# A change to a kernel

A Trainium2 kernel in Tile. Each change is traced through the code before it is run; then its result is given, and at the end why.

## The inputs

From the reference program:

~~~python
kernel_name = 'mk_flamingo_gated_d1_seqx_r8_0289f3'
~~~

The reference program's inputs, by name, type and shape:

~~~text
x: float32 [32, 64, 512]
ctx_4096: float32 [32, 64, 512]
fside_Bx32xSxS2_0: float32 [32, 32, 64, 64]
mask_BxSxS2_bk0: bool [32, 64, 64]
g_xattn: float32 [1]
g_ffn: float32 [1]
L0_xattn_Wq: float32 [512, 4096]
L0_xattn_Wk: float32 [512, 4096]
L0_xattn_Wv: float32 [512, 4096]
L0_xattn_Wo: float32 [4096, 512]
L0_ffn_weight: float32 [512, 512]
L0_ffn_bias: float32 [512]
L0_ffn_lora_A: float32 [3, 16, 512]
L0_ffn_lora_B: float32 [3, 512, 16]
L0_ffn_lora_start_indices: int32 [4]
~~~

## The kernel

This version passes the check below. Lines that stand in the diff are not repeated here, as marked.

~~~python
import math
from contextlib import ExitStack
import concourse.bass as bass
import concourse.tile as tile
from concourse import mybir
from concourse.masks import make_identity
from concourse._compat import with_exitstack
F32 = mybir.dt.float32
F32R = mybir.dt.float32r
I32 = mybir.dt.int32
U8 = mybir.dt.uint8
AF = mybir.ActivationFunctionType
ALU = mybir.AluOpType
AX = mybir.AxisListType
P = 128
D = 512
KT = D // P
H = 32
S = 64
NB = 32
NPH = 2
# ... lines 22 to 66 stand in the diff
        nc.vector.bn_stats(stats, xt)
        nc.vector.bn_aggr(mv, stats)
    def ln_rstd(mv, nm, eng=None):
        eng = eng or nc.vector
        n = mv.shape[1]
        v = st.tile([P, n], F32, tag="v", name=f"v{nm}")
        eng.tensor_scalar(v, mv[:, :, 1], EPS, None, ALU.add)
        y = st.tile([P, n], F32, tag="y", name=f"y{nm}", bufs=3)
        eng.tensor_scalar(y.bitcast(I32), v.bitcast(I32), -0.5, float(0x5F3759DF), ALU.mult, ALU.add)
        eng.tensor_scalar(v, v, -0.5, None, ALU.mult)
        a = st.tile([P, n], F32, tag="a", name=f"a{nm}")
        for it in range(3):
            eng.tensor_tensor(a, y, y, ALU.mult)
# ... lines 80 to 300 stand in the diff
    nc.vector.tensor_scalar(pj4, pi, 4, 3, ALU.logical_shift_right, ALU.bitwise_and)
    target = const.tile([P, 1], F32, name="target")
    nc.vector.tensor_copy(target, pj4)
    nc.vector.tensor_scalar(target, target, 2.0, None, ALU.add)
    lastrow = const.tile([P, 1], F32, name="lastrow")
    nc.vector.tensor_copy(lastrow, pi)
    nc.vector.tensor_scalar(lastrow, lastrow, float(P - 1), None, ALU.is_equal)
    sti = const.tile([P, 4], I32, name="sti")
    nc.sync.dma_start(out=sti, in_=starts.partition_broadcast(P))
    stf = const.tile([P, 4], F32, name="stf")
    nc.vector.tensor_copy(stf, sti)
    bi = const.tile([P, NB], I32, name="bi")
    nc.gpsimd.iota(bi, pattern=[[1, NB]], base=0, channel_multiplier=0)
    bf = const.tile([P, NB], F32, name="bf")
    nc.vector.tensor_copy(bf, bi)
    cnt = const.tile([P, NB], F32, name="cnt")
    nc.vector.tensor_scalar(cnt, bf, stf[:, 0:1], None, ALU.is_ge)
    for j in range(1, 4):
# ... lines 319 to 482 stand in the diff
    import numpy as np
    import concourse.bacc as bacc
    from concourse.bass_utils import run_bass_kernel_spmd
# ... lines 486 to 491 stand in the diff
        "bias": C(A(fside_Bx32xSxS2_0).reshape(NPH, NT, 2, H, S, S).transpose(0, 3, 2, 4, 1, 5)
                  .reshape(NPH, H, P, NT * S)),
# ... lines 494 to 503 stand in the diff
        "lb": C(A(L0_ffn_lora_B).transpose(0, 2, 1).reshape(NL * R, D)),
        "starts": A(L0_ffn_lora_start_indices),
    }
    nc = bacc.Bacc("TRN2", target_bir_lowering=False, num_devices=1)
    args = [nc.dram_tensor(n, a.shape, mybir.dt.from_np(a.dtype), kind="ExternalInput").ap()
            for n, a in arrays.items()]
    args.append(nc.dram_tensor("out", (ntok // P, P, D), F32, kind="ExternalOutput").ap())
    with tile.TileContext(nc) as tc:
        flamingo_block(tc, *args)
    r = run_bass_kernel_spmd(nc, [arrays], core_ids=[0])
    return r.results[0]["out"].reshape(NB, S, D)
~~~

## The check

Each version is built for the chip and then run in the instruction-level simulator with its race detector on. The run must end, and the outputs must be finite and agree with the reference within bounds. A version can fail by a data race, a semaphore race, a deadlock, NaN or inf, wrong values, a read of memory that it has not written, or a refusal by the build. The simulator fills memory that was never written with NaN and refuses most reads of bytes that still belong to an earlier tile. Tile gives a tile its slot at its first write; tiles of one tag take their slots in the order in which the code first writes them, while other ready work may be reordered; a deadlock over slots is found when the kernel is built. The race detector takes semaphore waits and drains, with what follows from them, as order. Queue order serves between TensorE's matmuls and transposes, except in the row-tile case below; on another engine it does not order a compute instruction's write after an earlier compute instruction's read, whatever the distance. It also counts as data races, when nothing orders them, two engines on one PSUM bank and 32-partition quadrant, reads included; two matmuls from different row tiles of one tiling mode into one bank and quadrant; and two Pool instructions in which different Q7 cores both read or both write the same 16 partitions, the cores being counted from each operand's start partition. A wait on an engine's compute instruction covers its earlier compute instructions. Most reads of SBUF or PSUM bytes last written under another tensor's name are refused, padding included.

## Change 1, to the kernel above

~~~diff
--- before.py
+++ after.py
@@ -22,45 +22,49 @@
 TP = NB * S // NPH
 NCH = TP // 512
 NT = TP // P
-GV = 4
-GO = 2
+NPR = H // 2
+NG = H // 8
 R = 16
 NL = 3
 EPS = 1e-5
 BIG = 1e30
-NRAW = 8
 SCALE = 1.0 / math.sqrt(128.0)
+X_TAGS = [f"x{i}" for i in range(7)]
+Y_TAGS = [f"y{i}" for i in range(7)] + ["z0", "z1"]
+ORDER = ("p1", "p6", "p5", "p2", "p7", "p3", "p4")
 @with_exitstack
 def flamingo_block(ctx: ExitStack, tc: tile.TileContext, x, ctxT, bias, mask, gx, gf,
                    wq, wk, wv, wo, wffn, bffn, la, lb, starts, out):
     nc = tc.nc
     PS = bass.MemoryType.PSUM
     const = ctx.enter_context(tc.tile_pool(name="const", bufs=1))
-    acts = ctx.enter_context(tc.tile_pool(name="acts", bufs=1))
-    raws = ctx.enter_context(tc.tile_pool(name="raws", bufs=NRAW))
-    wpool = ctx.enter_context(tc.tile_pool(name="w", bufs=2))
-    wvp = ctx.enter_context(tc.tile_pool(name="wv", bufs=1))
-    att = ctx.enter_context(tc.tile_pool(name="att", bufs=1))
-    sm = ctx.enter_context(tc.tile_pool(name="sm", bufs=2))
+    slot = ctx.enter_context(tc.tile_pool(name="slot", bufs=1))
+    wbp = ctx.enter_context(tc.tile_pool(name="wb", bufs=10))
+    rwp = ctx.enter_context(tc.tile_pool(name="rw", bufs=1))
+    kqp = ctx.enter_context(tc.tile_pool(name="kq", bufs=2))
+    rows = ctx.enter_context(tc.tile_pool(name="rows", bufs=3))
     st = ctx.enter_context(tc.tile_pool(name="st", bufs=2))
     dram = ctx.enter_context(tc.tile_pool(name="dram", bufs=1, space=bass.MemoryType.DRAM))
-    pj = ctx.enter_context(tc.tile_pool(name="pj", bufs=4, space=PS))
-    pss = ctx.enter_context(tc.tile_pool(name="pss", bufs=2, space=PS))
-    psv = ctx.enter_context(tc.tile_pool(name="psv", bufs=2, space=PS))
+    psp = ctx.enter_context(tc.tile_pool(name="ps", bufs=8, space=PS))
     ident = const.tile([P, P], F32, name="ident")
     make_identity(nc, ident)
-    pt = const.tile([P, NT, P], F32, name="pt")
-    nc.gpsimd.memset(pt, 0.0)
     x1d = dram.tile([NT * P, D], F32, name="x1d")
-    def split(raw, hi, lo, lo_eng=None):
+    kd = [[dram.tile([P, 2, TP], F32, name=f"kd{p}_{n}") for n in range(NPR)] for p in range(NPH)]
+    vd = [[dram.tile([P, NT, 512], F32, name=f"vd{p}_{g}") for g in range(2 * NG)] for p in range(NPH)]
+    def big(tag, shape, dt, name):
+        return slot.tile(shape, dt, tag=tag, name=name)
+    def psum(name, shape=(P, 512)):
+        return psp.tile(list(shape), F32, tag="ps", name=name)
+    def split(raw, hi, lo, eng):
         nc.scalar.copy(hi, raw)
-        (lo_eng or nc.gpsimd).tensor_tensor(lo, raw, hi.bitcast(F32), ALU.subtract)
+        eng.tensor_tensor(lo, raw, hi.bitcast(F32), ALU.subtract)
     def mm3(ps, terms, start=True, stop=True):
         n = len(terms)
         i = 0
         for (ah, al), (bh, bl) in terms:
             for a, b in ((ah, bh), (ah, bl), (al, bh)):
-                nc.tensor.matmul(ps, a, b, start=start and i == 0, stop=stop and i == 3 * n - 1)
+                nc.tensor.matmul(ps, a, b, start=start and i == 0, stop=stop and i == 3 * n - 1,
+                                 skip_group_check=True)
                 i += 1
     def ln_moments(xt, mv, nm):
         stats = st.tile([P, 6], F32, tag="stats", name=f"stats{nm}")
@@ -80,221 +84,151 @@
             eng.tensor_tensor(a, a, v, ALU.mult)
             eng.tensor_scalar(a, a, 1.5, None, ALU.add)
             eng.tensor_tensor(y, y, a, ALU.mult)
-        return mv, y
-    def ln_stats(tiles, nm):
-        mv = st.tile([P, len(tiles), 2], F32, tag="mv", name=f"mv{nm}", bufs=3)
-        for t, xt in enumerate(tiles):
-            ln_moments(xt, mv[:, t, :], f"{nm}_{t}")
-        return ln_rstd(mv, nm)
-    def ln_apply(xt, stats, t, nm, keep=False):
-        mv, y = stats
-        xn = st.tile([P, D], F32, tag="xn", name=f"xn{nm}") if keep else xt
+        return y
+    def ln_apply(xn, xt, mv, y, t):
         nc.vector.tensor_scalar(xn, xt, mv[:, t, 0:1], y[:, t:t + 1], ALU.subtract, ALU.mult)
-        return xn
-    def transpose_split(xn, hi, lo, t, nm):
-        ps = pj.tile([P, KT, P], F32, tag="pj", name=f"tp{nm}")
+    def transposes(xn, nm):
+        ps = psum(f"tp{nm}", (P, KT, P))
         for kt in range(KT):
             nc.tensor.transpose(ps[:, kt, :], xn[:, kt * P:(kt + 1) * P], ident)
-        h = hi[:, :, t * P:(t + 1) * P]
-        nc.scalar.copy(h, ps)
-        nc.vector.tensor_tensor(lo[:, :, t * P:(t + 1) * P], ps, h.bitcast(F32), ALU.subtract)
-    def act_chunk(kind, c, nm):
-        hi = acts.tile([P, KT, 512], F32R, tag=f"{kind}h{c}", name=f"{kind}h{c}_{nm}")
-        lo = acts.tile([P, KT, 512], F32R, tag=f"{kind}l{c}", name=f"{kind}l{c}_{nm}")
-        return hi, lo
-    def load_row(src, nm):
-        xt = raws.tile([P, D], F32, tag="raw", name=nm)
-        nc.sync.dma_start(out=xt, in_=src)
-        return xt
-    def ctx_chunk(p, c, eng=None):
-        hi, lo = act_chunk("c", c, f"p{p}")
-        for kt in range(KT):
-            split(load_row(ctxT[p * NCH + c, kt], f"craw{p}_{c}_{kt}"), hi[:, kt, :], lo[:, kt, :], eng)
-        return hi, lo
-    def x_stats(p, c, tiles=None):
-        return ln_stats(tiles or [load_row(x[p * NT + c * 4 + t], f"xs{p}_{c}_{t}") for t in range(4)], f"x{p}_{c}")
-    def x_tile(p, stats, xs, t, tiles=None):
-        tt = p * NT + t
-        xt = tiles[t] if tiles else load_row(x[tt], f"xt{tt}")
-        xn = ln_apply(xt, stats[t // 4], t % 4, f"a{tt}")
-        transpose_split(xn, xs[t // 4][0], xs[t // 4][1], t % 4, f"a{tt}")
-    raw_of = {}
-    def fetch(key, src):
-        raw_of[key] = load_row(src, "raw" + "_".join(map(str, key)))
-    def fetch_step(n):
-        for key, src in plan(n):
-            fetch(key, src)
-    def plan(n):
-        h = n % H
-        todo = [(("wk", n), wk[h]), (("wq", n), wq[h])]
-        if n % 2 == 1:
-            todo += [(("wo", n - 1), wo[h - 1]), (("wo", n), wo[h])]
-        g = n // GV + 1
-        if g < NPH * H // GV or n % GV == 0:
-            for kt in {0: range(4) if n == 0 else (), 1: (0,), 2: (1, 2), 3: (3,)}[n % GV]:
-                gg = g if n else 0
-                todo.append((("wv", gg, kt), wv[gg % (H // GV), kt]))
-        return todo
-    wt = {}
-    def prep(key, eng=None):
-        raw = raw_of.pop(key)
-        kind = key[0]
-        nm = "_".join(map(str, key))
-        if kind == "wv":
-            if key[2] == 0:
-                wt[("wv", key[1])] = (wvp.tile([P, KT, 512], F32R, tag="wvh", name=f"{nm}h"),
-                                      wvp.tile([P, KT, 512], F32R, tag="wvl", name=f"{nm}l"))
-            hi, lo = wt[("wv", key[1])]
-            split(raw, hi[:, key[2], :], lo[:, key[2], :], eng)
-            return
-        shape = [P, 512] if kind == "wo" else [P, KT, P]
-        hi = wpool.tile(shape, F32R, tag=kind + "h", name=f"{nm}h")
-        lo = wpool.tile(shape, F32R, tag=kind + "l", name=f"{nm}l")
-        split(raw if kind == "wo" else raw.rearrange("p (k f) -> p k f", k=KT), hi, lo, eng)
-        wt[key] = hi, lo
-    def prep_step(n):
-        for key, src in plan(n):
-            prep(key)
+        return ps
+    def halves(nm):
+        return [rows.tile([P, 512], F32, tag="row", name=f"{nm}{kt}") for kt in range(2)]
+    def act_blocks(f, tags, nm, order=ORDER):
+        b11, b21, b12, b22 = [[f[j][:, 2 * i + kt, :] for kt in range(2)] for j in range(2) for i in range(2)]
+        out = {}
+        cnt = [0]
+        def make(q, raw):
+            t = big(tags[ORDER.index(q)], [P, 2, 2, 512], F32R, f"{nm}{q}")
+            for kt in range(2):
+                cnt[0] += 1
+                split(raw[kt], t[:, 0, kt], t[:, 1, kt], nc.gpsimd if cnt[0] % 3 == 0 else nc.vector)
+            out[q] = [(t[:, 0, kt], t[:, 1, kt]) for kt in range(2)]
+        def sub(o, a, b):
+            for kt in range(2):
+                nc.vector.tensor_tensor(o[kt], a[kt], b[kt], ALU.subtract)
+        t2 = None
+        raw = {"p1": b11, "p2": b21, "p3": b22, "p5": b11, "p7": b12, "p4": b21}
+        for q in order:
+            if q == "p6":
+                sub(b11, b12, b11)
+                sub(b12, b22, b12)
+                raw["p6"] = t2 = halves(f"{nm}t2_")
+                sub(t2, b22, b11)
+            if q == "p4":
+                sub(b21, b21, t2)
+            make(q, raw[q])
+        return out
+    def weight_blocks(raw, tile_of, nm, vec, lo_eng):
+        a11, a12, a21, a22 = raw
+        k = len(a11)
+        n = a11[0].shape[1] * k // 2
+        s2 = halves(f"{nm}s2_") if k == 2 else [rows.tile([P, 2 * n], F32, tag="row", name=f"{nm}s2")]
+        out = {}
+        def make(q, r):
+            t = tile_of(q, f"{nm}{q}")
+            for i in range(k):
+                w = 2 * n // k
+                split(r[i], t[:, 0, i * w:(i + 1) * w], t[:, 1, i * w:(i + 1) * w], lo_eng)
+            out[q] = [(t[:, 0, kt * n:(kt + 1) * n], t[:, 1, kt * n:(kt + 1) * n]) for kt in range(2)]
+        def op(o, a, b, f):
+            for i in range(k):
+                vec.tensor_tensor(o[i], a[i], b[i], f)
+        make("p1", a11)
+        op(a11, a11, a21, ALU.subtract)
+        op(s2, a22, a11, ALU.subtract)
+        make("p6", s2)
+        op(a21, a21, a22, ALU.add)
+        make("p5", a21)
+        make("p2", a12)
+        make("p7", a11)
+        op(a12, a12, s2, ALU.subtract)
+        make("p3", a12)
+        make("p4", a22)
+        return out
+    raw_of, wt = {}, {}
+    def fetch(kind, n, tag):
+        raw = rwp.tile([P, 4 * 256], F32, tag=tag, name=f"raw{kind}{n}")
+        nc.sync.dma_start(out=raw, in_={"k": wk, "q": wq, "o": wo}[kind][n % NPR])
+        raw_of[kind, n] = raw
+    def prep(kind, n):
+        raw = raw_of.pop((kind, n))
+        wt[kind, n] = weight_blocks(
+            [[raw[:, i * 256:(i + 1) * 256]] for i in range(4)],
+            lambda q, nm: wbp.tile([P, 2, 256], F32R, tag="wb", name=nm), f"w{kind}{n}", nc.vector, nc.gpsimd)
+    def fetch_v(p, g, raw):
+        for i in range(4):
+            nc.sync.dma_start(out=raw[i], in_=wv[g, i])
+        raw_of["v", p, g] = raw
+    def prep_v(p, g, rot):
+        wt["v", p, g] = weight_blocks(
+            [[r[:, i * 512:(i + 1) * 512] for i in range(2)] for r in raw_of.pop(("v", p, g))],
+            lambda q, nm: big(rot[(7 * g + ORDER.index(q)) % 9], [P, 2, 1024], F32R, nm),
+            f"wv{p}_{g}", nc.vector, nc.gpsimd)
+    def product(ps, q, w, a, sl, first):
+        if sl is None:
+            terms = [(w[q][kt], a[q][kt]) for kt in range(2)]
+        else:
+            terms = [(tuple(b[:, sl] for b in a[q][kt]), w[q][kt]) for kt in range(2)]
+        mm3(ps, terms, start=first)
+    def unit(w, a, sl, dst, nm, carry=(), last=()):
+        def add(o, i, ps):
+            nc.vector.tensor_tensor(o, ps, i, ALU.add)
+        px = psum(f"px{nm}")
+        product(px, "p1", w, a, sl, True)
+        nc.scalar.copy(dst[1, 0], px)
+        for f in carry:
+            f()
+        py = psum(f"py{nm}")
+        product(py, "p6", w, a, sl, True)
+        add(dst[0, 1], dst[1, 0], py)
+        pz = psum(f"pz{nm}")
+        product(pz, "p5", w, a, sl, True)
+        add(dst[1, 1], dst[1, 0], pz)
+        product(px, "p2", w, a, sl, False)
+        nc.scalar.copy(dst[0, 0], px)
+        product(py, "p7", w, a, sl, False)
+        add(dst[1, 1], dst[1, 1], py)
+        product(pz, "p3", w, a, sl, False)
+        add(dst[0, 1], dst[0, 1], pz)
+        for f in last:
+            f()
+        def end():
+            product(py, "p4", w, a, sl, False)
+            add(dst[1, 0], dst[1, 0], py)
+        return end
+    def k_dst(kt):
+        return {(i, j): kt[:, i, j * 512:(j + 1) * 512] for i in range(2) for j in range(2)}
     def load_mask(p):
         m8 = st.tile([P, 512], U8, tag="m8", name=f"m8{p}", bufs=1)
         nc.sync.dma_start(out=m8, in_=mask[p])
-        mf = raws.tile([P, NT, S], F32, tag="raw", name=f"mf{p}")
+        mf = rows.tile([P, NT, S], F32, tag="row", name=f"mf{p}")
         nc.vector.tensor_copy(mf.rearrange("p a b -> p (a b)"), m8)
         rv = const.tile([P, NT], F32, tag=f"rv{p}", name=f"rv{p}")
         nc.vector.tensor_reduce(rv, mf, AX.X, ALU.max)
+        nc.vector.tensor_scalar(rv, rv, tg["x"], None, ALU.mult)
         madd = const.tile([P, NT, S], F32, tag="madd", name=f"madd{p}")
         nc.vector.tensor_scalar(madd, mf, -1.0, BIG, ALU.add, ALU.mult)
         return madd, rv
-    def proj_T(w, xs, dst, nm, chunks=range(NCH)):
-        for c in chunks:
-            ps = pj.tile([P, 512], F32, tag="pj", name=f"p{nm}_{c}")
-            mm3(ps, [((w[0][:, kt, :], w[1][:, kt, :]), (xs[c][0][:, kt, :], xs[c][1][:, kt, :]))
-                     for kt in range(KT)])
-            nc.scalar.copy(dst[:, c * 512:(c + 1) * 512], ps)
-    def v_tile(w, cs, t, nm):
-        hi, lo = cs[t // 4]
-        sl = slice((t % 4) * P, (t % 4 + 1) * P)
-        ps = pj.tile([P, 512], F32, tag="pj", name=f"pv{nm}_{t}")
-        mm3(ps, [((hi[:, kt, sl], lo[:, kt, sl]), (w[0][:, kt, :], w[1][:, kt, :])) for kt in range(KT)])
-        return ps
-    def v_out(ps, t, nm):
-        vt = att.tile([P, 512], F32, tag=f"v{t}", name=f"v{nm}_{t}")
-        nc.scalar.copy(vt, ps)
-        return vt
-    def v_tiles(w, cs, ts, nm):
-        return [v_out(v_tile(w, cs, t, nm), t, nm) for t in ts]
-    def scores(qT, kT, nm):
-        ps = pss.tile([P, NT, S], F32, tag="pss", name=f"ps{nm}")
-        for t in range(NT):
-            for b in range(2):
-                tok = slice(t * P + b * S, t * P + (b + 1) * S)
-                nc.tensor.matmul(ps[b * S:(b + 1) * S, t, :], qT[:, tok], kT[:, tok], start=True, stop=True)
-        return ps
-    def load_bias(p, h, madd, nm):
-        braw = sm.tile([P, NT, S], F32, tag="braw", name=f"braw{nm}")
-        nc.sync.dma_start(out=braw.rearrange("p a b -> p (a b)"), in_=bias[p, h])
-        nc.gpsimd.tensor_tensor(braw, braw, madd, ALU.add)
-        return braw
-    def softmax(ps, braw, rv, pt, nm):
-        s = sm.tile([P, NT, S], F32, tag="s", name=f"s{nm}", bufs=1)
-        nc.vector.scalar_tensor_tensor(s, ps, SCALE, braw, ALU.mult, ALU.add)
-        mx = st.tile([P, NT], F32, tag="mx", name=f"mx{nm}")
-        nc.vector.tensor_reduce(mx, s, AX.X, ALU.max)
-        nc.vector.tensor_tensor(s, s, mx.unsqueeze(2).to_broadcast([P, NT, S]), ALU.subtract)
-        e = sm.tile([P, NT, S], F32, tag="e", name=f"e{nm}")
-        nc.scalar.activation(e, s, AF.Exp)
-        sums = st.tile([P, NT], F32, tag="sums", name=f"sums{nm}")
-        nc.vector.tensor_reduce(sums, e, AX.X, ALU.add)
-        r = st.tile([P, NT], F32, tag="r", name=f"r{nm}")
-        nc.vector.reciprocal(r, sums)
-        nc.vector.tensor_tensor(r, r, rv, ALU.mult)
-        nc.vector.tensor_tensor(e, e, r.unsqueeze(2).to_broadcast([P, NT, S]), ALU.mult)
-        for b in range(2):
-            for qi in range(2):
-                for ki in range(2):
-                    src = slice(b * 64 + qi * 32, b * 64 + qi * 32 + 32)
-                    dst = slice(b * 64 + ki * 32, b * 64 + ki * 32 + 32)
-                    nc.vector.transpose(pt[dst, :, src.start:src.stop], e[src, :, ki * 32:(ki + 1) * 32])
-    def pv(vs, hg, pt, nm):
-        hi = att.tile([P, TP], F32R, tag=f"ch", name=f"ch{nm}", bufs=2)
-        lo = att.tile([P, TP], F32R, tag=f"cl", name=f"cl{nm}", bufs=2)
-        for c in range(NCH):
-            ps = psv.tile([P, 512], F32, tag="psv", name=f"po{nm}_{c}")
-            for i in range(4):
-                t = c * 4 + i
-                nc.tensor.matmul(ps[:, i * P:(i + 1) * P], vs[t][:, hg * P:(hg + 1) * P], pt[:, t, :],
-                                 start=True, stop=True)
-            sl = slice(c * 512, (c + 1) * 512)
-            nc.scalar.copy(hi[:, sl], ps)
-            nc.vector.tensor_tensor(lo[:, sl], ps, hi[:, sl].bitcast(F32), ALU.subtract)
-        return hi, lo
-    acc = {}
-    def oproj(p, cs, ws, h, t, nm):
-        ps = pj.tile([P, 512], F32, tag="pj", name=f"pa{nm}_{t}")
-        sl = slice(t * P, (t + 1) * P)
-        mm3(ps, [((c[0][:, sl], c[1][:, sl]), w) for c, w in zip(cs, ws)])
-        if h == GO - 1:
-            acc[t] = att.tile([P, 512], F32, tag=f"acc{t}", name=f"acc{p}_{t}")
-            nc.vector.tensor_copy(acc[t], ps)
-        elif h < H - 1:
-            nc.vector.tensor_tensor(acc[t], ps, acc[t], ALU.add)
-        else:
-            nc.vector.scalar_tensor_tensor(acc[t], ps, tg["x"], acc[t], ALU.mult, ALU.add)
     mv2 = const.tile([P, NPH * NT, 2], F32, name="mv2")
-    def residual(p):
-        for t in range(NT):
-            xt = load_row(x[p * NT + t], f"xr{p}_{t}")
-            nc.vector.scalar_tensor_tensor(acc[t], acc[t], tg["x"], xt, ALU.mult, ALU.add)
-    pend = []
-    def o_pair():
-        if len(pend) < GO:
-            return
-        p, h = pend[-1][1:]
-        ws = [wt[("wo", p * H + h - 1)], wt[("wo", p * H + h)]]
-        for t in range(NT):
-            oproj(p, [q[0] for q in pend], ws, h, t, f"{p}_{h}")
-            if h == H - 1:
-                if p < NPH - 1:
-                    nc.sync.dma_start(out=x1d[t * P:(t + 1) * P, :], in_=acc[t])
-                if p == NPH - 1:
-                    ln_moments(acc[t], mv2[:, p * NT + t, :], f"r{p}_{t}")
-                    if t % 4 == 3:
-                        ffn_rstd(p * NCH + t // 4)
-        if h == H - 1 and p < NPH - 1:
-            for t in range(NT):
-                ln_moments(acc[t], mv2[:, p * NT + t, :], f"r{p}_{t}")
-        if h == H - 1 - GO:
-            residual(p)
-        pend.clear()
-    def pv_of(prev):
-        p, h, vs = prev
-        pend.append((pv(vs, h % GV, pt, f"{p}_{h}"), p, h))
-    NS = NPH * H
-    def qk_tiles(n):
-        return (att.tile([P, TP], F32, tag="kT", name=f"kT{n}"), att.tile([P, TP], F32, tag="qT", name=f"qT{n}"))
-    fetch(("wk", 0), wk[0])
-    prep(("wk", 0), nc.vector)
-    cs = [ctx_chunk(0, 0, nc.vector)]
-    for kt in range(KT):
-        fetch(("wv", 0, kt), wv[0, kt])
-    for kt in range(KT):
-        prep(("wv", 0, kt), nc.vector)
-    cs.append(ctx_chunk(0, 1))
-    x0 = []
-    for t in range(NT):
-        xt = att.tile([P, 512], F32, tag=f"acc{t}", name=f"x0_{t}")
-        nc.sync.dma_start(out=xt, in_=x[t])
-        x0.append(xt)
-    fetch(("wq", 0), wq[0])
-    prep(("wq", 0))
-    stats = [x_stats(0, c, x0[c * 4:(c + 1) * 4]) for c in range(NCH)]
     tg = {}
+    fetch("k", 0, "r0")
+    f = [big("f0", [P, KT, 512], F32, "c0_0"), big("f1", [P, KT, 512], F32, "c0_1")]
+    def load_ctx(p, f):
+        for j in range(2):
+            for kt in range(KT):
+                nc.sync.dma_start(out=f[j][:, kt, :], in_=ctxT[p * NCH + j, kt])
+    load_ctx(0, f)
+    fetch("k", 1, "r1")
     for nm, src in (("x", gx), ("f", gf)):
         raw = const.tile([P, 1], F32, name=f"g{nm}r")
         nc.sync.dma_start(out=raw, in_=src.partition_broadcast(P))
         t = const.tile([P, 1], F32, name=f"g{nm}t")
         nc.scalar.activation(t, raw, AF.Tanh)
         tg[nm] = t
+    prep("k", 0)
+    xc = act_blocks(f, X_TAGS, "c0", ("p1", "p2", "p6", "p5", "p7", "p3", "p4"))
+    prep("k", 1)
     pi = const.tile([P, 1], I32, name="pi")
     nc.gpsimd.iota(pi, pattern=[[0, 1]], base=0, channel_multiplier=1)
     pj4 = const.tile([P, 1], I32, name="pj4")
@@ -319,164 +253,313 @@
         nc.vector.scalar_tensor_tensor(cnt, bf, stf[:, j:j + 1], cnt, ALU.is_ge, ALU.add)
     amask = const.tile([P, NB], F32, name="amask")
     nc.vector.tensor_scalar(amask, cnt, target, lastrow, ALU.is_equal, ALU.add)
-    kT, qT = qk_tiles(0)
-    wv_t = wt[("wv", 0)]
-    xs = [act_chunk("x", c, "p0") for c in range(NCH)]
-    proj_T(wt[("wk", 0)], cs, kT, "k0", (0,))
-    vs = v_tiles(wv_t, cs, range(4), "0")
-    proj_T(wt[("wk", 0)], cs, kT, "k0", (1,))
-    madd, rv = load_mask(0)
-    braw = load_bias(0, 0, madd, "0")
-    for t in range(4, NT):
-        x_tile(0, stats, xs, 2 * t - 8, x0)
-        x_tile(0, stats, xs, 2 * t - 7, x0)
-        vs += v_tiles(wv_t, cs, (t,), "0")
-    fetch_step(1)
-    proj_T(wt[("wq", 0)], xs, qT, "q0")
-    prev = None
+    carry = []
+    def x_load(p, t):
+        xt = rows.tile([P, D], F32, tag="row", name=f"xt{p}_{t}")
+        nc.sync.dma_start(out=xt, in_=x[p * NT + t])
+        return xt
+    def x_norm(xt, p, t):
+        mv = st.tile([P, 1, 2], F32, tag="mv", name=f"mv{p}_{t}")
+        ln_moments(xt, mv[:, 0, :], f"x{p}_{t}")
+        ln_apply(xt, xt, mv, ln_rstd(mv, f"x{p}_{t}"), 0)
+    def x_turn(xt, f, p, t):
+        ps = transposes(xt, f"x{p}_{t}")
+        nc.scalar.copy(f[t // 4][:, :, (t % 4) * P:(t % 4 + 1) * P], ps)
+    def stage_a(p, xc, rot):
+        f = [big(f"f{j}", [P, KT, 512], F32, f"xf{p}_{j}") for j in range(2)]
+        xts = {}
+        for n in range(NPR):
+            g = p * NPR + n
+            kt = kqp.tile([P, 2, TP], F32, tag="kq", name=f"kT{g}")
+            carry[:] = [unit(wt.pop(("k", g)), xc, None, k_dst(kt), f"k{g}", tuple(carry))]
+            def store(kt=kt, n=n):
+                for i in range(2):
+                    nc.sync.dma_start(out=kd[p][n][:, i, :], in_=kt[:, i, :])
+            carry.append(store)
+            if n + 1 < NPR and ("k", g + 1) in raw_of:
+                prep("k", g + 1)
+            if n + 2 < NPR:
+                fetch("k", g + 2, f"r{n % 2}")
+            if n == 1:
+                t7 = big(rot[7], [P, 2, 1024], F32, f"wvr{p}_0a")
+                t8 = big(rot[8], [P, 2, 1024], F32, f"wvr{p}_0b")
+                fetch_v(p, 0, [t7[:, 0], t7[:, 1], t8[:, 0], t8[:, 1]])
+            if n == 8:
+                prep_v(p, 0, rot)
+            if 2 <= n < 10:
+                t = n - 2
+                if t == 0:
+                    xts[0] = x_load(p, 0)
+                if t < NT - 1:
+                    xts[t + 1] = x_load(p, t + 1)
+                x_norm(xts[t], p, t)
+            if 4 <= n < 12 and n % 2 == 1:
+                for t in (n - 5, n - 4):
+                    x_turn(xts[t], f, p, t)
+        for g in range(NG):
+            if g + 1 < NG:
+                fetch_v(p, g + 1, [rwp.tile([P, 1024], F32, tag=f"r{i}", name=f"wvr{p}_{g + 1}_{i}") for i in range(4)])
+            for t in range(4):
+                vt = kqp.tile([P, 4, 512], F32, tag="kq", name=f"vt{p}_{g}_{t}")
+                dst = {(i, j): vt[:, i * 2 + j, :] for i in range(2) for j in range(2)}
+                carry[:] = [unit(wt["v", p, g], xc, slice(t * P, (t + 1) * P), dst, f"v{p}_{g}_{t}", tuple(carry))]
+                def store(vt=vt, g=g, t=t):
+                    for i in range(2):
+                        for j in range(2):
+                            nc.sync.dma_start(out=vd[p][2 * g + i][:, j * 4 + t, :], in_=vt[:, i * 2 + j, :])
+                carry.append(store)
+                if t == 1:
+                    if g + 1 < NG:
+                        prep_v(p, g + 1, rot)
+                    else:
+                        xq = act_blocks(f, [rot[(7 * NG + i) % 9] for i in range(7)], f"x{p}")
+            if g == NG - 1:
+                fetch("q", p * NPR, "r0")
+                fetch("q", p * NPR + 1, "r1")
+                prep("q", p * NPR)
+        return xq
+    def stage_b(p, xq, free, tail):
+        madd, rv = load_mask(p)
+        acc_t = [big(free[i], [P, 4, 512], F32, f"acc{p}_{i}") for i in range(2)]
+        acc = [acc_t[t // 4][:, t % 4, :] for t in range(NT)]
+        ch = big(free[2], [P, 2, TP], F32R, f"ch{p}")
+        cl = big(free[3], [P, 2, TP], F32R, f"cl{p}")
+        pt = big(free[4], [P, 2, NT, P], F32, f"pt{p}")
+        sm = big(free[8], [P, 4, NT, S], F32, f"sm{p}")
+        nc.gpsimd.memset(pt, 0.0)
+        def acc_load():
+            for t in range(NT):
+                nc.sync.dma_start(out=acc[t], in_=x[p * NT + t])
+        vq = {}
+        def load_v(q):
+            vq[q] = [big(free[5 + c], [P, 4, 512], F32, f"v{p}_{q}_{c}") for c in range(2)]
+            for c in range(2):
+                nc.sync.dma_start(out=vq[q][c], in_=vd[p][q][:, c * 4:(c + 1) * 4, :])
+        kts = {}
+        def load_k(n):
+            kts[n] = kqp.tile([P, 2, TP], F32, tag="kq", name=f"kB{p}_{n}")
+            nc.sync.dma_start(out=kts[n], in_=kd[p][n])
+        def load_bias(n):
+            for i in range(2):
+                b = sm[:, (2 * n + i) % 4]
+                nc.sync.dma_start(out=b.rearrange("p a b -> p (a b)"), in_=bias[p, 2 * n + i])
+                nc.gpsimd.tensor_tensor(b, b, madd, ALU.add)
+        def scores(n, i, qT, kT):
+            ps = psum(f"ps{p}_{n}_{i}", (P, NT, S))
+            for t in range(NT):
+                for b in range(2):
+                    tok = slice(t * P + b * S, t * P + (b + 1) * S)
+                    nc.tensor.matmul(ps[b * S:(b + 1) * S, t, :], qT[:, i, tok], kT[:, i, tok], start=True, stop=True)
+            return ps
+        def softmax(n, i, ps):
+            nm = f"{p}_{n}_{i}"
+            s = sm[:, (2 * n + i) % 4]
+            nc.vector.scalar_tensor_tensor(s, ps, SCALE, s, ALU.mult, ALU.add)
+            mx = st.tile([P, NT], F32, tag="mx", name=f"mx{nm}")
+            nc.vector.tensor_reduce(mx, s, AX.X, ALU.max)
+            nc.gpsimd.tensor_tensor(s, s, mx.unsqueeze(2).to_broadcast([P, NT, S]), ALU.subtract)
+            nc.scalar.activation(s, s, AF.Exp)
+            r = st.tile([P, NT], F32, tag="r", name=f"r{nm}")
+            nc.vector.tensor_reduce(r, s, AX.X, ALU.add)
+            nc.vector.reciprocal(r, r)
+            nc.vector.tensor_tensor(r, r, rv, ALU.mult)
+            nc.gpsimd.tensor_tensor(s, s, r.unsqueeze(2).to_broadcast([P, NT, S]), ALU.mult)
+            tp = rows.tile([P, NT, S], F32, tag="row", name=f"tp{nm}")
+            nc.vector.transpose(tp.rearrange("p a b -> p (a b)"), s.rearrange("p a b -> p (a b)"))
+            for b in range(2):
+                for qi in range(2):
+                    for ki in range(2):
+                        src = slice(b * 64 + qi * 32, b * 64 + qi * 32 + 32)
+                        dst = slice(b * 64 + ki * 32, b * 64 + ki * 32 + 32)
+                        nc.scalar.copy(pt[dst, i, :, src], tp[src, :, ki * 32:(ki + 1) * 32])
+        def pv(n):
+            for c in range(2):
+                for i in range(2):
+                    ps = psum(f"po{p}_{n}_{i}_{c}")
+                    hg = (2 * n + i) % 4
+                    for t in range(4):
+                        nc.tensor.matmul(ps[:, t * P:(t + 1) * P], vq[n // 2][c][:, t, hg * P:(hg + 1) * P],
+                                         pt[:, i, c * 4 + t, :], start=True, stop=True)
+                    sl = slice(c * 512, (c + 1) * 512)
+                    nc.scalar.copy(ch[:, i, sl], ps)
+                    nc.vector.tensor_tensor(cl[:, i, sl], ps, ch[:, i, sl].bitcast(F32), ALU.subtract)
+        def prep_o(n):
+            raw = raw_of.pop(("o", p * NPR + n))
+            t = big(free[7], [P, 2, 1024], F32R, f"wo{p}_{n}")
+            split(raw, t[:, 0], t[:, 1], nc.gpsimd)
+            wt["o", n] = t
+        def oproj(n, t):
+            w = wt["o", n]
+            ps = psum(f"pa{p}_{n}_{t}")
+            sl = slice(t * P, (t + 1) * P)
+            mm3(ps, [((ch[:, i, sl], cl[:, i, sl]), (w[:, 0, i * 512:(i + 1) * 512], w[:, 1, i * 512:(i + 1) * 512]))
+                     for i in range(2)])
+            nc.vector.tensor_tensor(acc[t], ps, acc[t], ALU.add)
+            if n == NPR - 1 and p < NPH - 1:
+                nc.sync.dma_start(out=x1d[t * P:(t + 1) * P, :], in_=acc[t])
+        late = []
+        for n in range(NPR):
+            g = p * NPR + n
+            qT = kqp.tile([P, 2, TP], F32, tag="kq", name=f"qT{g}")
+            end = unit(wt.pop(("q", g)), xq, None, k_dst(qT), f"q{g}", tuple(carry), tuple(late))
+            carry.clear()
+            late.clear()
+            end()
+            if n == 0:
+                load_k(0)
+                load_bias(0)
+                load_v(0)
+                acc_load()
+                fetch("o", g, "r2")
+            if n:
+                pv(n - 1)
+            pss = [scores(n, i, qT, kts[n]) for i in range(2)]
+            for i in range(2):
+                softmax(n, i, pss[i])
+            if n:
+                for t in range(NT - 1):
+                    oproj(n - 1, t)
+                late.append(lambda n=n: oproj(n - 1, NT - 1))
+            if n + 1 < NPR:
+                load_k(n + 1)
+                load_bias(n + 1)
+                prep("q", g + 1)
+                fetch("o", g + 1, f"r{2 + (n + 1) % 2}")
+                if n % 2 == 0 and n:
+                    load_v(n // 2)
+            if n + 2 < NPR:
+                fetch("q", g + 2, f"r{n % 2}")
+            if n == 0:
+                prep_o(0)
+            else:
+                late.append(lambda n=n: prep_o(n))
+            if n == NPR - 1:
+                for fn in late:
+                    fn()
+                late.clear()
+                tail(acc)
+                pv(n)
+                for t in range(NT):
+                    oproj(n, t)
+                    ln_moments(acc[t], mv2[:, p * NT + t, :], f"r{p}_{t}")
+        return acc
+    act, low, ffn_w, acc1 = {}, {}, {}, []
+    ftags = []
+    rk = [0]
+    def frow(nm):
+        rk[0] += 1
+        return rwp.tile([P, 512], F32, tag=f"r{rk[0] % 4}", name=nm)
     def x1_row(c, t, nm):
         r = (c % NCH) * 4 + t
-        return acc[r] if c // NCH == NPH - 1 else load_row(x1d[r * P:(r + 1) * P, :], f"{nm}{c}_{t}")
-    act, low, ffn_w = {}, {}, {}
+        if c // NCH == NPH - 1:
+            return acc1[r]
+        xt = frow(f"{nm}{c}_{t}")
+        nc.sync.dma_start(out=xt, in_=x1d[r * P:(r + 1) * P, :])
+        return xt
     def ffn_weights():
-        b2h = wpool.tile([P, 512], F32R, tag="wkl", name="b2h")
-        b2l = wpool.tile([P, 512], F32R, tag="wqh", name="b2l")
-        split(raw_of.pop("b2"), b2h, b2l)
-        a2 = wpool.tile([P, KT, P], F32R, tag="wkh", name="a2")
-        nc.gpsimd.memset(a2.bitcast(F32), 0.0)
-        ar = raw_of.pop("a2")
-        nc.scalar.copy(a2[:, :, 0:NL * R], ar)
-        nc.vector.tensor_tensor(a2[:, :, 64:64 + NL * R], ar, a2[:, :, 0:NL * R].bitcast(F32), ALU.subtract)
-        for kt in range(KT):
-            prep(("wv", "f", kt))
-        ffn_w.update(a2=a2, b2=(b2h, b2l), wf=wt[("wv", "f")])
-    def ffn_fetch():
-        ar = st.tile([P, KT, NL * R], F32, tag="xn", name="ar")
+        ar = frow("ar")[:, 0:KT * NL * R].rearrange("p (k r) -> p k r", k=KT)
         nc.sync.dma_start(out=ar, in_=la.rearrange("k p r -> p k r"))
-        br = raws.tile([P, 512], F32, tag="raw", name="br")
+        br = frow("br")
         nc.gpsimd.memset(br, 0.0)
         nc.sync.dma_start(out=br[0:NL * R, :], in_=lb)
         nc.sync.dma_start(out=br[64:64 + NL * R, :], in_=lb)
         nc.sync.dma_start(out=br[P - 1:P, :], in_=bffn.unsqueeze(0))
-        raw_of.update(a2=ar, b2=br)
+        b2 = [wbp.tile([P, 512], F32R, tag="wb", name=f"b2{i}") for i in range(2)]
+        split(br, b2[0], b2[1], nc.gpsimd)
+        a2 = wbp.tile([P, KT, P], F32R, tag="wb", name="a2")
+        nc.gpsimd.memset(a2.bitcast(F32), 0.0)
+        nc.scalar.copy(a2[:, :, 0:NL * R], ar)
+        nc.vector.tensor_tensor(a2[:, :, 64:64 + NL * R], ar, a2[:, :, 0:NL * R].bitcast(F32), ALU.subtract)
+        wf = [big(ftags[i], [P, KT, 512], F32R, f"wf{i}") for i in range(2)]
         for kt in range(KT):
-            fetch(("wv", "f", kt), wffn[kt])
+            raw = frow(f"wfr{kt}")
+            nc.sync.dma_start(out=raw, in_=wffn[kt])
+            split(raw, wf[0][:, kt, :], wf[1][:, kt, :], nc.gpsimd)
+        ffn_w.update(a2=a2, b2=b2, wf=wf)
     def ffn_rstd(c):
-        act[c] = ln_rstd(mv2[:, c * 4:(c + 1) * 4, :], f"f{c}", nc.gpsimd) + act_chunk("cx"[c // NCH], c % NCH, f"f{c}")
-    def ffn_norm(c, t):
-        mv, y = act[c][:2]
-        return ln_apply(x1_row(c, t, "xf"), (mv, y), t, f"f{c}_{t}", c // NCH == NPH - 1)
-    def ffn_tile(c, t, xn=None):
-        hi, lo = act[c][2:]
-        transpose_split(xn or ffn_norm(c, t), hi, lo, t, f"f{c}_{t}")
+        hl = [big(ftags[2 + 2 * (c % 2) + i], [P, KT, 512], F32R, f"fa{c}_{i}") for i in range(2)]
+        act[c] = (ln_rstd(mv2[:, c * 4:(c + 1) * 4, :], f"f{c}"), *hl)
+    def ffn_tile(c, t):
+        y, hi, lo = act[c]
+        xt = x1_row(c, t, "xf")
+        xn = rows.tile([P, D], F32, tag="row", name=f"xn{c}_{t}")
+        ln_apply(xn, xt, mv2[:, c * 4:(c + 1) * 4, :], y, t)
+        ps = transposes(xn, f"f{c}_{t}")
+        h = hi[:, :, t * P:(t + 1) * P]
+        nc.scalar.copy(h, ps)
+        nc.vector.tensor_tensor(lo[:, :, t * P:(t + 1) * P], ps, h.bitcast(F32), ALU.subtract)
     def ffn_lora(c):
-        hi, lo = act[c][2:]
+        y, hi, lo = act[c]
         a2 = ffn_w["a2"]
-        ps = pj.tile([P, 512], F32, tag="pj", name=f"pt{c}")
+        ps = psum(f"pt{c}")
         for kt in range(KT):
             nc.tensor.matmul(ps, a2[:, kt, :], hi[:, kt, :], start=kt == 0, stop=False)
             nc.tensor.matmul(ps, a2[:, kt, :], lo[:, kt, :], start=False, stop=kt == KT - 1)
-        tm = raws.tile([P, 8, S], F32, tag="raw", name=f"tm{c}")
+        tm = frow(f"tm{c}").rearrange("p (a b) -> p a b", b=S)
         nc.vector.scalar_tensor_tensor(
             tm, ps.rearrange("p (a b) -> p a b", b=S), lastrow,
             amask[:, c * 8:(c + 1) * 8].unsqueeze(2).to_broadcast([P, 8, S]), ALU.add, ALU.mult)
-        th = sm.tile([P, 512], F32R, tag="braw", name=f"th{c}")
-        tl = att.tile([P, 512], F32R, tag=("qT", "kT")[c % 2], name=f"tl{c}")
-        split(tm.rearrange("p a b -> p (a b)"), th, tl, nc.vector)
-        low[c] = th, tl
+        tt = kqp.tile([P, 2, 512], F32R, tag="kq", name=f"thl{c}")
+        split(tm.rearrange("p a b -> p (a b)"), tt[:, 0], tt[:, 1], nc.vector)
+        low[c] = tt[:, 0], tt[:, 1]
     def ffn_out(c, t):
-        hi, lo = act[c][2:]
+        y, hi, lo = act[c]
         th, tl = low[c]
         wf = ffn_w["wf"]
         sl = slice(t * P, (t + 1) * P)
-        ps = pj.tile([P, 512], F32, tag="pj", name=f"py{c}_{t}")
+        ps = psum(f"pf{c}_{t}")
         mm3(ps, [((hi[:, kt, sl], lo[:, kt, sl]), (wf[0][:, kt, :], wf[1][:, kt, :])) for kt in range(KT)]
             + [((th[:, sl], tl[:, sl]), ffn_w["b2"])])
         xt = x1_row(c, t, "xo")
-        ot = sm.tile([P, D], F32, tag="e", name=f"ot{c}_{t}")
+        ot = rows.tile([P, D], F32, tag="row", name=f"ot{c}_{t}")
         w = D // 2 if c * 4 + t == NPH * NT - 1 else D
         for d in range(0, D, w):
             nc.vector.scalar_tensor_tensor(ot[:, d:d + w], ps[:, d:d + w], tg["f"], xt[:, d:d + w], ALU.mult, ALU.add)
             nc.sync.dma_start(out=out[c * 4 + t][:, d:d + w], in_=ot[:, d:d + w])
-    for n in range(NS):
-        p, h = divmod(n, H)
-        if n:
-            kT, qT = qk_tiles(n)
-            proj_T(wt[("wk", n)], cs, kT, f"k{n}")
-            if h == 0:
-                madd, rv = load_mask(p)
-            braw = load_bias(p, h, madd, f"{n}")
-            if h == 0:
-                xs = [act_chunk("x", c, f"p{p}") for c in range(NCH)]
-                wv_t = wt[("wv", n // GV)]
-                first = []
-                for t in range(2):
-                    first.append(v_tile(wv_t, cs, t, f"{n}"))
-                    x_tile(p, stats, xs, t)
-                pv_of(prev)
-                vs = [v_out(ps, t, f"{n}") for t, ps in enumerate(first)]
-                for t in range(2, NT):
-                    vs += v_tiles(wv_t, cs, (t,), f"{n}")
-                    x_tile(p, stats, xs, t)
-            if n == NS - 1:
+    rot = Y_TAGS
+    res = X_TAGS
+    for p in range(NPH):
+        xq = stage_a(p, xc, rot)
+        qt = [rot[(7 * NG + i) % 9] for i in range(7)]
+        rest = [t for t in rot if t not in qt]
+        free = res + rest
+        if p < NPH - 1:
+            nf = [big(f"f{j}", [P, KT, 512], F32, f"c{p + 1}_{j}") for j in range(2)]
+            def tail(acc, p=p, nf=nf, qt=qt):
+                load_ctx(p + 1, nf)
+                fetch("k", (p + 1) * NPR, "r0")
+                fetch("k", (p + 1) * NPR + 1, "r1")
+                prep("k", (p + 1) * NPR)
+                tail.xc = act_blocks(nf, qt, f"c{p + 1}")
+            stage_b(p, xq, free, tail)
+            xc = tail.xc
+        else:
+            def tail(acc):
+                acc1.extend(acc)
+                ftags.extend(qt)
+                ffn_weights()
                 ffn_rstd(0)
-                ffn_rstd(1)
-                normed = [ffn_norm(0, t) for t in range(4)]
-            proj_T(wt[("wq", n)], xs, qT, f"q{n}")
-            if h:
-                if n == NS - 1:
-                    ffn_tile(0, 0, normed[0])
-                    ffn_tile(0, 1, normed[1])
-                pv_of(prev)
-                if h % GV == 0:
-                    vs = v_tiles(wt[("wv", n // GV)], cs, range(NT), f"{n}")
-        if n + 1 < NS:
-            prep_step(n + 1)
-        if h == H - 1 and p < NPH - 1:
-            cs = [ctx_chunk(p + 1, c, nc.vector) for c in range(NCH)]
-        if n + 2 < NS:
-            fetch_step(n + 2)
-        if n == NS - 2:
-            ffn_fetch()
-        if n == NS - 1:
-            ffn_weights()
-            ffn_tile(0, 2, normed[2])
-            ffn_tile(0, 3, normed[3])
-            normed = [ffn_norm(1, t) for t in range(4)]
-        ps = scores(qT, kT, f"{n}")
-        softmax(ps, braw, rv, pt, f"{n}")
-        o_pair()
-        if p < NPH - 1 and h in (H - 4, H - 3):
-            if h == H - 4:
-                stats = []
-            stats.append(x_stats(p + 1, h - H + 4))
-        prev = (p, h, vs)
-    ffn_lora(0)
-    for t in range(4):
-        ffn_tile(1, t, normed[t])
-    for t in range(3):
-        ffn_out(0, t)
-    ffn_lora(1)
-    ffn_out(0, 3)
-    pv_of(prev)
-    o_pair()
-    for t in range(3):
-        ffn_out(1, t)
-    ffn_tile(2, 0)
-    ffn_tile(2, 1)
-    ffn_out(1, 3)
-    ffn_tile(2, 2)
-    ffn_tile(2, 3)
-    ffn_lora(2)
-    for t in range(4):
-        ffn_tile(3, t)
-    ffn_out(2, 0)
-    ffn_out(2, 1)
-    ffn_lora(3)
-    ffn_out(2, 2)
-    ffn_out(2, 3)
-    for t in range(4):
-        ffn_out(3, t)
+                for t in range(4):
+                    ffn_tile(0, t)
+                ffn_lora(0)
+                for t in range(4):
+                    ffn_out(0, t)
+            stage_b(p, xq, free, tail)
+            ffn_rstd(1)
+            for t in range(4):
+                ffn_tile(1, t)
+            ffn_lora(1)
+            for t in range(4):
+                ffn_out(1, t)
+            for c in (2, 3):
+                ffn_rstd(c)
+                for t in range(4):
+                    ffn_tile(c, t)
+            for c in (2, 3):
+                ffn_lora(c)
+                for t in range(4):
+                    ffn_out(c, t)
+        res, rot = qt, free
 def kernel(x, ctx_4096, fside_Bx32xSxS2_0, mask_BxSxS2_bk0, g_xattn, g_ffn, L0_xattn_Wq, L0_xattn_Wk,
            L0_xattn_Wv, L0_xattn_Wo, L0_ffn_weight, L0_ffn_bias, L0_ffn_lora_A, L0_ffn_lora_B,
            L0_ffn_lora_start_indices):
@@ -486,6 +569,8 @@
     A = np.asarray
     C = np.ascontiguousarray
     ntok = NB * S
+    def pairs(w):
+        return C(A(w).reshape(2, 2, P, NPR, 2, P).transpose(3, 2, 4, 0, 1, 5).reshape(NPR, P, 1024))
     arrays = {
         "x": C(A(x).reshape(ntok // P, P, D)),
         "ctxT": C(A(ctx_4096).reshape(NPH * NCH, 512, KT, P).transpose(0, 2, 3, 1)),
@@ -494,10 +579,10 @@
         "mask": C(A(mask_BxSxS2_bk0).reshape(NPH, NT, 2, S, S).transpose(0, 2, 3, 1, 4).reshape(NPH, P, NT * S)),
         "gx": A(g_xattn),
         "gf": A(g_ffn),
-        "wq": C(A(L0_xattn_Wq).reshape(KT, P, H, P).transpose(2, 1, 0, 3).reshape(H, P, KT * P)),
-        "wk": C(A(L0_xattn_Wk).reshape(KT, P, H, P).transpose(2, 1, 0, 3).reshape(H, P, KT * P)),
-        "wv": C(A(L0_xattn_Wv).reshape(KT, P, H // GV, GV * P).transpose(2, 0, 1, 3)),
-        "wo": C(A(L0_xattn_Wo).reshape(H, P, D)),
+        "wq": pairs(L0_xattn_Wq),
+        "wk": pairs(L0_xattn_Wk),
+        "wv": C(A(L0_xattn_Wv).reshape(2, 2, P, NG, 2, 512).transpose(3, 4, 0, 2, 1, 5).reshape(NG, 4, P, 1024)),
+        "wo": C(A(L0_xattn_Wo).reshape(NPR, 2, P, D).transpose(0, 2, 1, 3).reshape(NPR, P, 1024)),
         "wffn": C(A(L0_ffn_weight).T.reshape(KT, P, D)),
         "bffn": A(L0_ffn_bias),
         "la": C(A(L0_ffn_lora_A).reshape(NL * R, D).T.reshape(KT, P, NL * R)),
~~~

### Trace

1. Hunks in order.
- Constants: `NPR`=16, `NG`=4, slot tags `X_TAGS` (7), `Y_TAGS` (9), `ORDER`.
- Pools: `slot` (bufs 1), `wb` (10), `rw` (1), `kq` (2), `rows` (3); one PSUM tag "ps" with 8 banks; DRAM tiles `kd`, `vd`; `skip_group_check=True` in `mm3`.
- Helpers: `act_blocks`, `weight_blocks`, `unit` (seven-product scheme on banks px, py, pz); `rv` now multiplied by `tg["x"]`; prologue loads `f0`, `f1`.
- Main body: `stage_a` (K, V to DRAM), `stage_b` (Q, softmax, PV, O), FFN on tags r0..r3, tag rotation over p.
- Host layouts of `wq`, `wk`, `wv`, `wo`.

2. SBUF per partition, in bytes.
- `slot`: 16 tags plus f0, f1, each 2·2·512·4 = 8192, so 147456.
- `wb`: 10×2048 = 20480.
- `rw`: 4×4096 = 16384.
- `kq`: 2×8192 = 16384.
- `rows`: 3×2048 = 6144.
- Subtotal 206848.
- `const`: ident 512, madd 2048, mv2 128, bi/bf/cnt/amask 512, two rv and about ten small tiles, 400 to 1500 depending on padding.
- `st`: m8 512, fifteen small slots, 480 to 1900.
- Total 211400 to 214000.

The Trainium skill, "SBUF — State Buffer", gives about 208 KiB (212992) usable. With 32-byte padding per partition the total is near 211500 and fits; the margin is about 1.5 KiB and the exact padding is not in the printed lines.

3. Is the scheme in `unit` right? `weight_blocks` yields p1=A11, p6=S2=A22−A11+A21, p5=S1=A21+A22, p2=A12, p7=S3=A11−A21, p3=A12−S2, p4=A22. `act_blocks` yields p1=B11, p6=T2=B22−(B12−B11), p5=T1=B12−B11, p2=B21, p7=B22−B12, p3=B22, p4=B21−T2.
- dst10=P1; dst01=P1+P6; dst11=P1+P5; dst00=P1+P2.
- py=P6+P7 gives dst11=P1+P5+P6+P7=C22.
- pz=P5+P3 gives dst01=P1+P6+P5+P3=C12.
- py=P6+P7+P4' with P4'=A22(B21−T2) gives dst10=P1+P6+P7−A22·T4=C21.

All four match Winograd's form. In both orders p1 is split before `sub(b11, b12, b11)`, and p2 before `sub(b21, b21, t2)`.

4. Block indices. `b11, b21, b12, b22` run j outer, i inner: b(k-half i, token chunk j). `pairs` gives columns (head in pair, k-half, kt, 128), so a12 is head 0, k-half 1; `k_dst` row i is head i. For V, `wv[g]` block (feature half, k-half) with columns (kt, 512); dst(i,j) goes to `vd[p][2*g+i][:, j*4+t]`. `pv(n)` reads `vq[n // 2]` with `hg=(2n+i)%4`: n=3, i=1 is head 7, q=1, hg=3, features 512+384. Consistent.

5. Reading px mid-group and then accumulating with `start=False`: does a bit get cleared? Each of px, py, pz is a whole bank, and every `start=True` in between targets another tile. The Trainium skill, "PSUM — Partial Sum Buffer", allows a synchronised mid-group read and says that `first_mm` on that bank clears bits. In code order the live banks of a unit peak at three (px, py, pz), the carried py being live only beside px, and `oproj` in `last` comes beside py; eight exist.

6. Can "wb" deadlock? Unit g holds 7 tiles; `prep(g+1)` writes 7 more into 10 slots. Its p1, p6, p5 take free slots; p2, p7, p3, p4 need releases of four of g's tiles, whose readers are in `unit` g, traced earlier. Only g's p4 is read later, in `end()`, and peak need is 8. In p=0's `tail`, q weights are already finished, since `end()` is called at once.

7. "kq" with two slots. In `unit` g, `nc.scalar.copy(dst[1, 0], px)` first writes kT g; `carry` then finishes and stores kT g−1, so kT g+1 finds a slot. In `stage_b` n=0, qT takes kT/vt's other slot, `carry` stores the last vt, and `load_k(0)` follows. qT n+1 and `kts[n+1]` wait on `scores(n)`, traced earlier. `thl2` and `thl3` are used one after the other.

8. "row" with three slots. xt0, xt1 at n=2, xt2 at n=3; xt3 at n=4 needs xt0, released by `x_turn` at n=5 (t=0,1), traced later. Is that a cycle? `x_turn(0)` needs `x_norm(0)`, a PSUM tile and tag f0. PSUM tiles are first written in code order, so units 4 and 5 come first; these need `prep("k")` s2 rows. `prep("k", 5)` at n=4 allocates s2 on tag "row" while xt0, xt1, xt2 are live. Step 9 follows this.

9. Row order: n=2: s2(k3), xt0, xt1. n=3: s2(k4), xt2; `4 <= n` fails, so no `x_turn`. The condition for prep: at n=0 `("k", 1)` was popped in the prologue, so nothing; fetch k2. At n=1 prep k2, and so on. At n=3, s2(k4) takes the third slot, is released after `op(a12, a12, s2)`, and xt2 takes it. At n=4, `prep("k", 5)` writes `s2` with `op(s2, a22, a11, ALU.subtract)`: xt0, xt1, xt2 fill all three slots. xt0 and xt1 are released only by the transposes in `x_turn` at n=5, xt2 at n=7.

10. Can `x_turn(xts[0])` run before s2(k5)? Its tile `psum("tpx0_0")` has tag "ps". In code it is first written after px, py, pz of unit k5, traced at the top of n=5. Tiles of one tag are first written in code order, so the transposes follow `product(px, "p1", ...)` and `product(py, "p6", ...)` of k5. The p6 product reads weight tile p6, made by `make("p6", s2)` from s2(k5). The cycle: s2(k5) needs a "row" slot; the slot needs `x_turn(0)`; its PSUM tile comes after py of k5; py needs p6, which needs s2(k5). No other row tile is live to release, and xt3, loaded at n=4, queues behind as well. It occurs at p=0, n=4 on every schedule.

11. Remaining places, briefly.
- `rv` reads `tg["x"]`, written in the prologue; `acc` starts from x and adds gated output, matching the removed `residual`.
- The softmax transposes 32×32 blocks in place of partition; `pt[dst, i, :, src]` takes `tp[src, :, ki block]`, and off-diagonal parts stay at the memset zero.
- GpSimd operands `s`, `mx`, `r`, `madd` are SBUF.
- `load_v(n // 2)` at n=2 is traced after `pv(1)` and before `pv(2)`.
- `sm` quarters (2n+i)%4 are each loaded before first read.
- For p=0, `mv2` rows 0..7 are written before `ffn_rstd(0)`.
- At n=8 `prep_v` adds two more row tiles, which would jam likewise.

12. The arithmetic, layouts and PSUM use close. The space total of step 2 is close to the limit and could be refused, but that is only possible. The slot cycle of steps 9 and 10 follows from `bufs=3` on `rows` and the printed trace order, and is certain; the build should report it as a deadlock over slots.

Verdict before the run: it deadlocks (chance of passing: 7 in 100).

### Result

The version deadlocked.

~~~text
DeadlockException: Deadlock detected!
Tile pt0_3003 (needed by I-3005, InstMemset from kernel.py::329) is waiting for a slot of tag 'x4' of pool 'slot' (bufs=1); all of that tag's slots are held by c0p7_212.
Tile wvr0_2_2_2125 (needed by I-2129, InstDMACopy from kernel.py::161) is waiting for a slot of tag 'r2' of pool 'rw' (bufs=1); all of that tag's slots are held by wvr0_1_2_1846.
Tile wvr0_2_3_2126 (needed by I-2130, InstDMACopy from kernel.py::161) is waiting for a slot of tag 'r3' of pool 'rw' (bufs=1); all of that tag's slots are held by wvr0_1_3_1847.
Tile acc0_0_2999 (needed by I-3080, InstDMACopy from kernel.py::332) is waiting for a slot of tag 'x0' of pool 'slot' (bufs=1); all of that tag's slots are held by c0p1_184.
Tile acc0_1_3000 (needed by I-3084, InstDMACopy from kernel.py::332) is waiting for a slot of tag 'x1' of pool 'slot' (bufs=1); all of that tag's slots are held by c0p6_202.
Tile m81_10004 (needed by I-10005, InstDMACopy from kernel.py::204) is waiting for a slot of tag 'm8' of pool 'st' (bufs=1); all of that tag's slots are held by m80_2990.
Tile wv0_1p4_2004 (needed by I-2005, InstTensorCopy from kernel.py::59) is waiting for a slot of tag 'y4' of pool 'slot' (bufs=1); all of that tag's slots are held by wv0_0p7_1204.
Tile rawk7_826 (needed by I-827, InstDMACopy from kernel.py::152) is waiting for a slot of tag 'r1' of pool 'rw' (bufs=1); all of that tag's slots are held by rawk5_610.
Tile rawk8_946 (needed by I-947, InstDMACopy from kernel.py::152) is waiting for a slot of tag 'r0' of pool 'rw' (bufs=1); all of that tag's slots are held by rawk6_718.
Tile wk5s2_692 (needed by I-697, InstTensorTensor from kernel.py::136) is waiting for a slot of tag 'row' of pool 'rows' (bufs=3); all of that tag's slots are held by xt0_0_502, xt0_1_504, xt0_2_612.
If the tiles on a line above must be live at the same time, raise bufs= for their tag or give some of them another tag.
  line 596, in kernel: with tile.TileContext(nc) as tc:
~~~

## Trying a fix

Steps 9 and 10 found it: wk5s2_692, needed by I-697, waits for tag 'row', bufs=3, held by xt0_0_502, xt0_1_504 and xt0_2_612. The repair must release rows sooner, since SBUF leaves little space for a fourth; step 11's jam at n=8 ends too.

~~~diff
--- before.py
+++ after.py
@@ -294,7 +294,5 @@
                     xts[t + 1] = x_load(p, t + 1)
                 x_norm(xts[t], p, t)
-            if 4 <= n < 12 and n % 2 == 1:
-                for t in (n - 5, n - 4):
-                    x_turn(xts[t], f, p, t)
+                x_turn(xts[t], f, p, t)
         for g in range(NG):
             if g + 1 < NG:
~~~

Each x row is now released in the iteration that normalises it. One prefetched row remains beside one `s2` in ordinary iterations, or two in `prep_v` at n=8, so three slots suffice. The transposes' PSUM tiles then precede the next unit's, and `f0` and `f1` are already free. The other waits look downstream. The near-full SBUF total and values never yet simulated remain the risks. Chance of passing: 73 in 100.

The patched version passed the check.

The pass confirms that tracing `x_turn` beside `x_norm` breaks the cycle; the patched version was not run on a chip. It cures the fault, giving up the lag of two or three iterations and the paired transposes.

"must release rows sooner" is too strong: five rows would serve the old schedule, and the 10 `wb` slots exceed step 6's peak by two. "step 11's jam at n=8 ends too" names the wrong tiles: the `s2` of k9 would jam there, while the two halves of `prep_v` would only wait, as the hindsight shows.

## Why change 1 failed

The work that releases a slot may not itself depend on the tile that waits for that slot. The rule comes from the check's text: tiles of one tag are first written in code order, which ties `x_turn` to the units traced before it.

Before the change, the x rows that `x_tile` took had a tag each at p=0 (`acc{t}`) and the eight slots of tag `raw` at p=1, no `s2` shared them, and `x_tile` normalised and transposed in one call.

On a chip. The build stops while the instructions are being ordered, so no program exists and nothing reaches a chip.

The trace in hindsight. Steps 9 and 10 decided it.

Step 6 is false for one trip: "readers are in `unit` g, traced earlier". The prologue's `prep("k", 1)` is traced before unit k0. No cycle arises, since unit k0 needs no k1 tile, and the rows behind its operands (`s2` of k0 and the two `t2` halves of `act_blocks`) are first written before the `s2` of k1.

Step 2 rested on guessed padding. The patched version leaves every pool's size as it was and builds, which settles the space doubt. Its simulator pass agrees with steps 3 and 4.

Step 11 is false where it says that the row tiles of `prep_v` "would jam likewise". They would wait for `x_turn` of row 4 at n=9, whose PSUM tile follows unit k9, and that unit reads no V weight, so the wait would end. In the old schedule with three slots, the tiles that at p=0 would jam as the `s2` of k5 does are the `s2` of k7 at n=6 and of k9 at n=8; the failing build reached neither. In the patched version one xt tile plus the two halves of `prep_v` fill three slots.

To carry over. When tiles share a pool tag, such as prefetched rows and short-lived scratch, count the live tiles per loop trip against `bufs`. At each overflow, check whether the releasing reader needs the waiting tile, directly or because a tile of its own comes in code order, on its tag, after work that needs the waiting tile. If it depends neither on the waiting tile nor on any work that must come after that tile, the overflow is only a wait.
